# A change to a kernel

A Trainium2 kernel in Tile. Each change is traced through the code before it is run; then its result is given, and at the end why.

## The inputs

From the reference program:

~~~python
kernel_name = 'mk_adaln_d1_jaxref_r4_a8c630'
_drawn_inputs = setup_inputs
def setup_inputs(seed: int=0):
    np.random.seed(seed)
    _w = jnp.asarray
    def _L0_attn_setup():
        import jax, jax.numpy as jnp
        import numpy as np
        B, S, DIM = (2, 512, 256)
        H, DH = (16, 64)
        WIN = 128
        key = jax.random.key(seed)
        k1, k2, k3 = jax.random.split(key, 3)
        x = jax.random.normal(k1, (B, S, DIM), dtype=jnp.float32)
        Wqkv = jax.random.normal(k2, (DIM, 3 * H * DH), dtype=jnp.float32) * DIM ** (-0.5)
        Wout = jax.random.normal(k3, (H * DH, DIM), dtype=jnp.float32) * (H * DH) ** (-0.5)
        return {'x': x, 'Wqkv': Wqkv, 'Wout': Wout}
    _L0_attn_in = _L0_attn_setup()
    def _L0_ffn_setup():
        import math
        import jax, jax.numpy as jnp
        import numpy as np
        B, L, D, FF, E, K = (4, 512, 256, 1024, 8, 2)
        CAPACITY_FACTOR = 1.25
        T = B * L
        CAP = math.ceil(CAPACITY_FACTOR * T * K / E)
        key = jax.random.key(seed)
        ks = jax.random.split(key, 7)
        return {'h': jax.random.normal(ks[0], (B, L, D), dtype=jnp.float32), 'gate_w': 0.02 * jax.random.normal(ks[1], (E, D), dtype=jnp.float32), 'gate_b': jnp.zeros((E,), dtype=jnp.float32), 'W1': 0.02 * jax.random.normal(ks[2], (E, D, FF), dtype=jnp.float32), 'b1': jnp.zeros((E, FF), dtype=jnp.float32), 'W2': 0.02 * jax.random.normal(ks[3], (E, FF, D), dtype=jnp.float32), 'b2': jnp.zeros((E, D), dtype=jnp.float32)}
    _L0_ffn_in = _L0_ffn_setup()
    _L0_c = _w((lambda *s: np.random.randn(*s).astype(np.float32) * 0.05)(2, 256))
    _L0_wmod = _w((lambda *s: np.random.randn(*s).astype(np.float32) * 0.05)(256, 6 * 256) * 256 ** (-0.5))
    _d = {'L0_attn_x': _L0_attn_in['x'], 'L0_attn_Wqkv': _L0_attn_in['Wqkv'], 'L0_attn_Wout': _L0_attn_in['Wout'], 'L0_ffn_gate_w': _L0_ffn_in['gate_w'], 'L0_ffn_gate_b': _L0_ffn_in['gate_b'], 'L0_ffn_W1': _L0_ffn_in['W1'], 'L0_ffn_b1': _L0_ffn_in['b1'], 'L0_ffn_W2': _L0_ffn_in['W2'], 'L0_ffn_b2': _L0_ffn_in['b2'], 'L0_c': _L0_c, 'L0_wmod': _L0_wmod}
    _x0 = _d['L0_attn_x']
    _d['L0_attn_x'] = jax.random.normal(jax.random.fold_in(jax.random.key(seed), 1), (2, 2048, 256), dtype=_x0.dtype)
    del _x0
    return _d
def setup_inputs(seed=0):
    import zlib
    import numpy as np
    out = dict(_drawn_inputs(seed))
    spreads = {'L0_ffn_gate_b': (0.0, 0.8), 'L0_ffn_b1': (0.0, 0.8), 'L0_ffn_b2': (0.0, 0.8)}
    factors = {'L0_ffn_gate_w': 5.811, 'L0_ffn_W1': 7.522, 'L0_ffn_W2': 6.024}
    for name, (base, spread) in spreads.items():
        noise = np.random.default_rng([zlib.crc32(name.encode()), seed]).standard_normal(out[name].shape)
        drawn = base * np.exp(spread * noise) if base else spread * noise
        out[name] = jnp.asarray(drawn.astype(out[name].dtype))
    for name, factor in factors.items():
        out[name] = (out[name] * factor).astype(out[name].dtype)
    return out
~~~

## The kernel

This version passes the check below. Parts that the changes do not touch are left out, as marked.

~~~python
from contextlib import ExitStack
import concourse.bass as bass
import concourse.tile as tile
from concourse import mybir
from concourse._compat import with_exitstack
from concourse.masks import make_identity
FP = mybir.dt.float32
FR = mybir.dt.float32r
I32 = mybir.dt.int32
AF = mybir.ActivationFunctionType
ALU = mybir.AluOpType
AX = mybir.AxisListType
PSUM = bass.MemoryType.PSUM
DRAM = bass.MemoryType.DRAM
P = 128
EPS = 1e-5
MASKED = -1e30
LOG_TINY = -87.33654
BIG = 3.0e38
@with_exitstack
def adaln_block_kernel(
    ctx: ExitStack,
# ... lines 23 to 35 left out
):
    nc = tc.nc
    B, S, D = x.shape
    DH = 64
    H = wqkv.shape[1] // 3 // DH
    HD = H * DH
    E, _, FF = w1.shape
    CAP = 640
    KC = 2
    BUF = KC * CAP
    NSLOT = E * BUF
    T = B * S
    NT = T // P
    ND = D // P
    NP = H // 2
    NF = FF // P
    NB = BUF // P
    SBT = 2
    NG = NT // SBT
    GPB = S // P // SBT
    TS = SBT * P
    EARLY = 4 * P
    WIDE = 6
    QSCALE = DH ** -0.5
    ROW = D + 2 + B * E
    TOK = D
    WGT = D + 2
    xf = x.rearrange("b s d -> (b s) d")
    of = out.rearrange("b s d -> (b s) d")
    dram = ctx.enter_context(tc.tile_pool(name="dram", bufs=1, space=DRAM))
    xbuf = dram.tile([NSLOT, ROW], FP, name="xbuf", tag="xbuf")
    const = ctx.enter_context(tc.tile_pool(name="const", bufs=1))
    bigw = ctx.enter_context(tc.tile_pool(name="bigw", bufs=1))
    stage = ctx.enter_context(tc.tile_pool(name="stage", bufs=2))
    ring = {}
    def bank(name, shape=(P, 512)):
        return ring["pool"].tile(list(shape), FP, tag="ring", name=name, bufs=ring["bufs"])
    ident = const.tile([P, P], FP, name="ident")
    gbr = const.tile([P, B, D], FP, name="gbr")
    rowd = dram.tile([B, 4, D], FP, name="rowd", tag="rowd")
    b1T = const.tile([P, E * NF], FP, name="b1T")
    tri = const.tile([P, P], FP, name="tri")
    ones = const.tile([P, P], FP, name="ones")
    gwT = const.tile([P, ND, E], FP, name="gwT")
    gbias = const.tile([P, E], FP, name="gbias")
    rev = const.tile([P, E], FP, name="rev")
    pref = const.tile([P, NT + 1, KC, E], FP, name="pref")
    tokid = const.tile([P, NT], I32, name="tokid")
    shift = const.tile([P, 2], FP, name="shift")
    fill = const.tile([P, E], I32, name="fill")
    eps = const.tile([P, SBT], FP, name="eps")
    mhalf = const.tile([P, SBT], FP, name="mhalf")
    xp = ctx.enter_context(tc.tile_pool(name="xp", bufs=3))
    cl = ctx.enter_context(tc.tile_pool(name="close", bufs=2))
    small = ctx.enter_context(tc.tile_pool(name="small", bufs=3))
    rows = {}
    def load_rows(b):
        rows["at"] = cl.tile([P, 3, D], FP, tag="rows", name=f"rows_{b}", bufs=1)
        nc.sync.dma_start(
            out=rows["at"].rearrange("p i d -> p (i d)"),
            in_=rowd[b : b + 1, 0:3, :].rearrange("a i d -> a (i d)").to_broadcast([P, 3 * D]),
        )
    def split(hi, lo, raw, scale=None, eng=nc.vector, keep=False):
        if scale is None:
            parts = [nc.scalar.copy(hi, raw), eng.tensor_tensor(lo, raw, hi, ALU.subtract)]
            for p in parts if keep else ():
                tc.keep_in_program_order(p)
        else:
            nc.scalar.mul(hi, raw, scale)
            nc.vector.scalar_tensor_tensor(lo, raw, scale, hi, ALU.mult, ALU.subtract)
    def load(src, shape, name, pool=stage):
        raw = pool.tile(shape, FP, tag="raw", name=f"raw_{name}", bufs=2)
        nc.sync.dma_start(out=raw, in_=src)
        return raw
    def load_split(hi, lo, src, shape, name, scale=None, pool=stage, eng=nc.vector):
        split(hi, lo, load(src, shape, name, pool), scale, eng)
    class Expert:
        def __init__(self, e):
            self.e, self.w, self.raws, self.pieces = e, None, {}, self.steps()
        def parts(self):
            if self.w is None:
                tag = ("big", "odd")[self.e % 2]
                self.w = bigw.tile(
                    [P, 2, ND * FF + NF * D], FR, tag=tag, name=f"we_{self.e}", bufs=1
                )
            return (
                self.w[:, :, 0 : ND * FF].rearrange("p a (k f) -> p a k f", k=ND),
                self.w[:, :, ND * FF :].rearrange("p a (k d) -> p a k d", k=NF),
            )
        def get(self, i):
            e, s = self.e, slice(i % 2 * FF // 2, (i % 2 + 1) * FF // 2)
            if i < 2:
                src, shape = w1[e, :, s].rearrange("(k p) f -> p k f", p=P), [P, ND, FF // 2]
            else:
                src, shape = w2[e, s, :].rearrange("(k p) d -> p k d", p=P), [P, NF // 2, D]
            self.raws[i] = load(src, shape, f"w_{e}_{i}")
        def use(self, i):
            wa, wb = self.parts()
            if i < 2:
                s = slice(i * FF // 2, (i + 1) * FF // 2)
                hi, lo = wa[:, 0, :, s], wa[:, 1, :, s]
            else:
                s = slice((i - 2) * NF // 2, (i - 1) * NF // 2)
                hi, lo = wb[:, 0, s, :], wb[:, 1, s, :]
            split(hi, lo, self.raws.pop(i), keep=self.e > 1)
        def steps(self):
            ahead = 2 if self.e < 2 else 0
            for i in range(ahead):
                self.get(i)
            if ahead:
                yield
            for i in range(4):
                if not ahead:
                    self.get(i)
                self.use(i)
                if ahead and i + ahead < 4:
                    self.get(i + ahead)
                yield
    attn = ExitStack()
    aw = attn.enter_context(tc.tile_pool(name="attn_w", bufs=1))
    wq = bigw.tile([P, 2, ND, 3 * HD], FR, tag="big", name="wq")
    wo = aw.tile([P, 2, NP, D], FR, name="wo")
    after = aw.tile([P, P], FP, name="after")
    within = aw.tile([P, P], I32, name="within")
    kr = bigw.tile([P, 2, NP, 2 * SBT, P], FR, tag="odd", name="kr")
    cols = aw.tile([P, 2, ND, B], FP, name="cols")
    def load_x(g):
        xg = xp.tile([P, SBT, D], FP, tag="x", name=f"x_{g}")
        nc.sync.dma_start(
            out=xg, in_=xf[g * TS : (g + 1) * TS, :].rearrange("(t p) d -> p t d", p=P)
        )
        return xg
    wk = attn.enter_context(tc.tile_pool(name="work", bufs=2, reuse_waits="tile"))
    psa = attn.enter_context(tc.tile_pool(name="psa", bufs=2, space=PSUM, reuse_waits="tile"))
    ring.update(pool=psa, bufs=6)
    def norm_stats(src, name):
        mv = small.tile([P, SBT, 2], FP, tag="mv", name=f"mv_{name}")
        for t in range(SBT):
            st = small.tile([P, 6], FP, tag="st", name=f"st_{name}_{t}")
            nc.vector.bn_stats(st, src[:, t, :])
            nc.vector.bn_aggr(mv[:, t, :], st)
        ve = small.tile([P, SBT], FP, tag="ve", name=f"ve_{name}")
        nc.gpsimd.tensor_tensor(ve, mv[:, :, 1], eps, ALU.add)
        rs = small.tile([P, SBT], FP, tag="rs", name=f"rs_{name}")
        nc.gpsimd.tensor_tensor(rs, ve, mhalf, ALU.pow)
        return mv, rs
    def passes(out_, pairs, start=True, stop=True, **kw):
        last = len(pairs) - 1
        for n, ((ah, al), (bh, bl)) in enumerate(pairs):
            for i, (a, b) in enumerate(((ah, bh), (ah, bl), (al, bh))):
                nc.tensor.matmul(
                    out=out_, lhsT=a, rhs=b,
                    start=start and n == 0 and i == 0,
                    stop=stop and n == last and i == 2, **kw,
                )
    qs, vs, xs, hs = {}, {}, {}, {}
    def norm(g):
        b = g // GPB
        xg = xs[g]
        mv, rs = norm_stats(xg, f"a{g}")
        yield
        z = wk.tile([P, SBT, D], FP, tag="t2", name=f"z_{g}")
        for t in range(SBT):
            nc.vector.tensor_scalar(
                z[:, t, :], xg[:, t, :], mv[:, t, 0:1], rs[:, t : t + 1],
                ALU.subtract, ALU.mult,
            )
        yield
        tp = bank(f"tp_h{g}")
        for k in range(ND):
            for t in range(SBT):
                nc.tensor.transpose(
                    tp[:, k * TS + t * P : k * TS + (t + 1) * P], z[:, t, k * P : (k + 1) * P], ident
                )
        hT = wk.tile([P, ND, TS], FP, tag="t2", name=f"hT_{g}")
        for k in range(ND):
            nc.vector.tensor_scalar(
                hT[:, k, :], tp[:, k * TS : (k + 1) * TS],
                cols[:, 1, k, b : b + 1], cols[:, 0, k, b : b + 1], ALU.mult, ALU.add,
            )
        yield
        hh = wk.tile([P, ND, TS], FR, tag="hh", name=f"hh_{g}")
        hl = wk.tile([P, ND, TS], FR, tag="hl", name=f"hl_{g}")
        nc.scalar.copy(hh, hT)
        yield
        nc.vector.tensor_tensor(hl, hT, hh, ALU.subtract)
        hs[g] = (hh, hl)
        yield
    def project_qk(g, p2, i):
        hh, hl = hs[g]
        slot = (g % 2) * SBT
        pq = bank(f"pq_{g}_{p2}_{i}")
        for j in range(2):
            f = slice(i * HD + (2 * p2 + j) * P, i * HD + (2 * p2 + j + 1) * P)
            passes(
                pq[:, j * TS : (j + 1) * TS],
                [
                    ((wq[:, 0, k, f], wq[:, 1, k, f]), (hh[:, k, :], hl[:, k, :]))
                    for k in range(ND)
                ],
            )
        if i == 0:
            qh = wk.tile([P, 2, TS], FR, tag="qh", name=f"qh_{g}_{p2}")
            ql = wk.tile([P, 2, TS], FR, tag="ql", name=f"ql_{g}_{p2}")
            qs[g, p2] = (qh, ql)
            src, dh, dl = pq.rearrange("p (j t) -> p j t", j=2), qh, ql
        else:
            src = pq.rearrange("p (j t n) -> p j t n", j=2, t=SBT)
            dh, dl = (kr[:, n, 2 * p2 : 2 * p2 + 2, slot : slot + SBT, :] for n in range(2))
        return dh, dl, src
    def part(dh, dl, src):
        nc.scalar.copy(dh, src)
        nc.vector.tensor_tensor(dl, src, dh, ALU.subtract)
    def project_v(g, t, hf):
        hh, hl = hs[g]
        pv = bank(f"pv_{g}_{t}_{hf}")
        f = slice(2 * HD + hf * 512, 2 * HD + (hf + 1) * 512)
        passes(
            pv,
            [
                (
                    (hh[:, k, t * P : (t + 1) * P], hl[:, k, t * P : (t + 1) * P]),
                    (wq[:, 0, k, f], wq[:, 1, k, f]),
                )
                for k in range(ND)
            ],
        )
        v = wl.tile([P, 512], FP, tag=f"v{t}{hf}", name=f"v_{g}_{t}_{hf}", bufs=1 + t)
        nc.scalar.copy(v, pv)
        vs[g, t, hf] = v
    first = norm(0)
    with tc.tile_pool(name="setup", bufs=1) as sp:
        cr = sp.tile([B * ND, P], FP, name="cr")
        nc.sync.dma_start(out=cr, in_=c.rearrange("b (k p) -> (b k) p", p=P))
        xs[0] = load_x(0)
        wm = sp.tile([P, ND, 6 * D], FP, name="wm")
        wmv = wmod.rearrange("(k p) f -> p k f", p=P)
        nc.sync.dma_start(out=wm[:, :, 0 : 2 * D], in_=wmv[:, :, 0 : 2 * D])
        gw = sp.tile([E, D], FP, name="gw")
        nc.scalar.dma_start(out=gw, in_=gate_w)
        b1r = sp.tile([E * NF, P], FP, name="b1r")
        nc.scalar.dma_start(out=b1r, in_=b1.rearrange("e (k p) -> (e k) p", p=P))
        nc.scalar.dma_start(
            out=gbias, in_=gate_b.rearrange("(a e) -> a e", a=1).to_broadcast([P, E])
        )
        make_identity(nc, ident)
        nc.gpsimd.memset(ones, 1.0)
        nc.gpsimd.affine_select(
            out=tri, in_=ones, pattern=[[1, P]], compare_op=ALU.is_gt, fill=0.0,
            base=0, channel_multiplier=-1,
        )
        zero = sp.tile([P, P], FP, name="zero")
        nc.gpsimd.memset(zero, 0.0)
        nc.gpsimd.affine_select(
            out=after, in_=zero, pattern=[[-1, P]],
            compare_op=ALU.is_ge, fill=MASKED, base=0, channel_multiplier=1,
        )
        wf = sp.tile([P, P], FP, name="wf")
        nc.gpsimd.affine_select(
            out=wf, in_=ones, pattern=[[1, P]], compare_op=ALU.is_gt, fill=0.0,
            base=0, channel_multiplier=-1,
        )
        nc.vector.tensor_copy(within, wf)
        irev = sp.tile([P, E], I32, name="irev")
        nc.gpsimd.iota(irev, pattern=[[-P, E]], base=E * P, channel_multiplier=0)
        nc.vector.tensor_copy(rev, irev)
        nc.gpsimd.iota(tokid, pattern=[[P, NT]], base=0, channel_multiplier=1)
        nc.vector.memset(pref[:, 0, :, :], 0.0)
        nc.vector.memset(eps, EPS)
        nc.vector.memset(mhalf, -0.5)
        next(first)
        sg = sp.tile([B * ND, P], FP, name="sg")
        nc.scalar.activation(sg, cr, AF.Exp, scale=-1.0)
        nc.vector.tensor_scalar(sg, sg, 1.0, None, ALU.add)
        nc.vector.reciprocal(sg, sg)
        nc.vector.tensor_tensor(sg, sg, cr, ALU.mult)
        tp = bank("tp_c")
        nc.tensor.transpose(tp[:, 0 : B * ND], sg, ident[0 : B * ND, 0 : B * ND])
        scT = sp.tile([P, B, ND], FP, name="scT")
        nc.vector.tensor_copy(scT.rearrange("p b k -> p (b k)"), tp[:, 0 : B * ND])
        mc = bank("mod_cols")
# ... lines 317 to 329 left out
        nc.vector.tensor_scalar(
            colf[:, ND * B : 2 * ND * B], mc[:, ND * B : 2 * ND * B], 1.0, None, ALU.add
        )
        for _ in first:
            pass
        for i in range(2):
            for j in range(3):
                f = slice(j * HD + i * HD // 2, j * HD + (i + 1) * HD // 2)
                load_split(
                    wq[:, 0, :, f], wq[:, 1, :, f], wqkv[:, f].rearrange("(k p) f -> p k f", p=P),
                    [P, ND, HD // 2], f"wq{i}_{j}", QSCALE if j == 0 else None,
                    pool=sp if (3 * i + j) % 2 else stage,
                    eng=nc.gpsimd if j == 1 or (i, j) == (0, 2) else nc.vector,
                )
        nc.sync.dma_start(out=wm[:, :, 2 * D :], in_=wmv[:, :, 2 * D :])
        for i in range(2):
            s = slice(i * NP // 2, (i + 1) * NP // 2)
            load_split(
                wo[:, 0, s, :], wo[:, 1, s, :],
                wout[i * HD // 2 : (i + 1) * HD // 2, :].rearrange("(k p) d -> p k d", p=P),
                [P, NP // 2, D], f"wo{i}", pool=stage if i else sp,
                eng=nc.gpsimd if i else nc.vector,
            )
        part(*project_qk(0, 0, 0))
        tp = bank("tp_g")
        for k in range(ND):
# ... lines 356 to 362 left out
        wide4 = sp.tile([B, 4, D], FP, name="wide4")
        sgn = sp.tile([B, D], FP, name="sgn")
        mag = sp.tile([B, D], FP, name="mag")
        for g in range(2):
# ... lines 367 to 376 left out
            nc.vector.tensor_scalar(sgn, gate, 0.0, 2.0, ALU.is_ge, ALU.mult)
            nc.vector.tensor_scalar(sgn, sgn, -1.0, None, ALU.add)
            nc.vector.tensor_tensor(mag, gate, sgn, ALU.mult)
            nc.vector.scalar_tensor_tensor(
# ... lines 381 to 384 left out
            else:
                nc.vector.tensor_scalar(wide4[:, 2, :], plain, 1.0, None, ALU.add)
        nc.sync.dma_start(out=rowd, in_=wide4)
        load_rows(0)
# ... lines 389 to 391 left out
        blank = stage.tile([P, ROW], FP, tag="raw", name="blank")
        nc.gpsimd.memset(blank, 0.0)
        nc.gpsimd.memset(blank[:, TOK : TOK + 1].bitcast(I32), 2 * T)
    def clear(i):
        for r0 in range(i * BUF, (i + 1) * BUF, CAP):
            tc.keep_in_program_order(
                nc.scalar.dma_start(
                    out=xbuf[r0 : r0 + CAP, :].rearrange("(p n) d -> p n d", p=P),
                    in_=blank.rearrange("p (a d) -> p a d", a=1).to_broadcast([P, CAP // P, ROW]),
                )
            )
    wl = attn.enter_context(tc.tile_pool(name="work_late", bufs=2, reuse_waits="tile"))
    early = attn.enter_context(tc.tile_pool(name="early", bufs=1, reuse_waits="tile"))
    def key_blocks(g, t):
        own = (g % 2) * SBT + t
        before = (own - 1) % (2 * SBT)
        if before < own:
            return slice(before, own + 1), 0
        return slice(own, before + 1, before - own), 1
    scs, pms, mxs, dens, pTs, avs = {}, {}, {}, {}, {}, {}
    def scores(g, hp):
        first = g % GPB == 0
        qh, ql = (a[:, hp % 2, :] for a in qs[g, hp // 2])
        sc = [bank(f"sc_{g}_{hp}_{h}", (P, SBT, 2 * P)) for h in range(2)]
        for t in range(SBT):
            blk, bef = key_blocks(g, t)
            lo = P if first and t == 0 else 0
            if lo:
                blk = slice(blk.start, blk.start + 1) if bef else slice(blk.stop - 1, blk.stop)
            for i in range(3):
                for h in range(2):
                    r = slice(h * DH, (h + 1) * DH)
                    q = (qh, qh, ql)[i]
                    nc.tensor.matmul(
                        out=sc[h][:, t, lo:],
# ... lines 427 to 431 left out
    def pack(g, hp):
        sc = scs.pop((g, hp))
        pm = wk.tile([P, 2, SBT, P], FP, tag="pm", name=f"pm_{g}_{hp}", bufs=4)
        first = g % GPB == 0
        for h in range(2):
            blocks = sc[h].rearrange("p t (n k) -> p (t n) k", n=2)
            if first:
                nc.vector.tensor_tensor(pm[:, h, 0, :], blocks[:, 1, :], after, ALU.add)
                ts, own, before = slice(1, 2), slice(3, 4), slice(2, 3)
            elif key_blocks(g, 0)[1]:
                ts, own, before = slice(0, 2), slice(0, 4, 3), slice(1, 3)
            else:
                ts, own, before = slice(0, 2), slice(1, 4, 2), slice(0, 4, 2)
            n = ts.stop - ts.start
            nc.scalar.copy(pm[:, h, ts, :], blocks[:, own, :])
            nc.vector.copy_predicated(
                pm[:, h, ts, :],
                within.rearrange("p (a k) -> p a k", a=1).to_broadcast([P, n, P]),
                blocks[:, before, :],
            )
        pms[g, hp] = pm
    def maximum(g, hp):
        mx = small.tile([P, 2, SBT], FP, tag="mx", name=f"mx_{g}_{hp}")
        nc.vector.tensor_reduce(
            mx.rearrange("p h t -> p (h t)"), pms[g, hp].rearrange("p h t k -> p (h t) k"), AX.X,
            ALU.max, negate=True,
        )
        mxs[g, hp] = mx
    def exps(g, hp, tiles):
        pm, mx = pms[g, hp], mxs[g, hp]
        if (g, hp) not in dens:
            dens[g, hp] = small.tile([P, 2, SBT], FP, tag="den", name=f"den_{g}_{hp}", bufs=4)
        den = dens[g, hp]
        for i in tiles:
            h, t = divmod(i, SBT)
            nc.scalar.activation(
                pm[:, h, t, :], pm[:, h, t, :], AF.Exp, bias=mx[:, h, t : t + 1],
                accum_out=den[:, h, t : t + 1],
            )
    def normalize(g, hp):
        pm, den = pms[g, hp], dens.pop((g, hp))
        rd = small.tile([P, 2, SBT], FP, tag="rd", name=f"rd_{g}_{hp}")
        nc.vector.reciprocal(rd, den)
        pmv = pm.rearrange("p h t k -> p (h t) k")
        nc.gpsimd.tensor_tensor(
            pmv, pmv,
            rd.rearrange("p h (t a) -> p (h t) a", a=1).to_broadcast([P, 2 * SBT, P]),
            ALU.mult,
        )
    tps = {}
    def turn(g, hp):
        pm = pms.pop((g, hp))
        tp = bank(f"tp_{g}_{hp}", (P, 2, SBT, P))
        for h in range(2):
            for t in range(SBT):
                nc.tensor.transpose(tp[:, h, t, :], pm[:, h, t, :], ident)
        tps[g, hp] = tp
    def unpack(g, hp):
        t0 = 1 if g % GPB == 0 else 0
        n = SBT - t0
        pT = wl.tile([P, 2, SBT, 2, P], FP, tag="pT", name=f"pT_{g}_{hp}")
        own = pT[:, :, :, 1, :]
        nc.scalar.copy(own, tps.pop((g, hp)))
        nc.gpsimd.affine_select(
            out=pT[:, :, t0:, 0, :], in_=own[:, :, t0:, :], pattern=[[0, 2], [0, n], [-1, P]],
            compare_op=ALU.is_gt, fill=0.0, base=0, channel_multiplier=1,
        )
        nc.gpsimd.affine_select(
            out=own, in_=own, pattern=[[0, 2], [0, SBT], [1, P]], compare_op=ALU.is_ge, fill=0.0,
            base=0, channel_multiplier=-1,
        )
        pTs[g, hp] = pT.rearrange("p h t b k -> p h (t b k)")
    def values(g, hp):
        pT = pTs.pop((g, hp))
        nm = f"{g}_{hp}"
        av = bank(f"av_{nm}", (P, TS))
        hf = hp // (NP // 2)
        f0 = (hp % (NP // 2)) * P
        parts = [(vs[g, 0, hf], P, 3 * P, 0), (vs[g, 1, hf], 3 * P, 4 * P, P)]
        if g % GPB:
            parts.append((vs[g - 1, 1, hf], 0, P, 0))
        for n, (v, lo, hi, q0) in enumerate(parts):
            for h in range(2):
                nc.tensor.matmul(
                    out=av[h * DH : (h + 1) * DH, q0 : q0 + hi - lo],
                    lhsT=v[:, f0 + h * DH : f0 + (h + 1) * DH],
                    rhs=pT[:, h, lo:hi],
                    start=(n == 0), stop=(n == len(parts) - 1), skip_group_check=True,
                )
        ah = wl.tile([P, TS], FR, tag="ah", name=f"ah_{nm}")
        al = wl.tile([P, TS], FR, tag="al", name=f"al_{nm}")
        avs[g, hp] = (ah, al)
        part(ah, al, av)
    pos = {}
    placed = []
    def out_project(g, hp):
        ah, al = avs.pop((g, hp))
        if hp == 0:
            pos[g] = psa.tile([P, SBT, D], FP, tag="po", name=f"po_{g}")
        for t in range(SBT):
            s = slice(t * P, (t + 1) * P)
            passes(
                pos[g][:, t, :],
                [((ah[:, s], al[:, s]), (wo[:, 0, hp, :], wo[:, 1, hp, :]))],
                start=(hp == 0 and t == 0), stop=(hp == NP - 1), skip_group_check=True,
            )
    def close(g):
        b = g // GPB
        j0 = g * SBT
        late = g >= NG - 2
        adder = nc.vector if late else nc.gpsimd
        po, xg = pos.pop(g), xs.pop(g)
        def wide2(a):
            return a.rearrange("p (t d) -> p t d", t=1).to_broadcast([P, SBT, D])
        h2 = cl.tile([P, SBT, ROW], FP, tag="h2", name=f"h2_{g}")
        hd = h2[:, :, 0:D]
        nc.vector.tensor_tensor(hd, po, wide2(rows["at"][:, 0, :]), ALU.mult)
        nc.vector.tensor_tensor(xg, xg, hd, ALU.add)
        nc.sync.dma_start(
            out=of[g * TS : (g + 1) * TS, :].rearrange("(t p) d -> p t d", p=P), in_=xg
        )
        yield
        mv, rs = norm_stats(xg, f"f{g}")
        yield
        for t in range(SBT):
            nc.vector.tensor_scalar(
                h2[:, t, 0:D], xg[:, t, :], mv[:, t, 0:1], rs[:, t : t + 1],
                ALU.subtract, ALU.mult,
            )
        adder.tensor_tensor(hd, hd, wide2(rows["at"][:, 2, :]), ALU.mult)
        adder.tensor_tensor(hd, hd, wide2(rows["at"][:, 1, :]), ALU.add)
        nc.gpsimd.memset(h2[:, :, D:ROW], 0.0)
        nc.gpsimd.tensor_copy(
            h2[:, :, TOK : TOK + 1].bitcast(I32),
            tokid[:, j0 : j0 + SBT].rearrange("p (t a) -> p t a", a=1),
        )
        if g % GPB == GPB - 1 and b + 1 < B:
            load_rows(b + 1)
        yield
        tp = bank(f"tp_f{g}")
        for t in range(SBT):
            for k in range(ND):
                o = t * ND + k
                nc.tensor.transpose(tp[:, o * P : (o + 1) * P], h2[:, t, k * P : (k + 1) * P], ident)
        h2T = cl.tile([P, SBT * ND, P], FP, tag="h2T", name=f"h2T_{g}", bufs=1)
        nc.scalar.copy(h2T.rearrange("p o t -> p (o t)"), tp)
        yield
        pl = bank(f"pl_{g}")
        for t in range(SBT):
            for k in range(ND):
                nc.tensor.matmul(
                    out=pl[:, t * E : (t + 1) * E], lhsT=h2T[:, t * ND + k, :], rhs=gwT[:, k, :],
                    start=(k == 0), stop=(k == ND - 1),
                )
        lg = small.tile([P, SBT, E], FP, tag="lg", name=f"lg_{g}")
        nc.vector.tensor_tensor(
            lg, pl[:, 0 : SBT * E].rearrange("p (t e) -> p t e", t=SBT),
            gbias.rearrange("p (a e) -> p a e", a=1).to_broadcast([P, SBT, E]), ALU.add,
        )
        def tile3(name):
            return small.tile([P, SBT, E], FP, tag=name, name=f"{name}_{g}", bufs=2)
        def tile2(name, n=SBT):
            return small.tile([P, n], FP, tag=name, name=f"{name}_{g}", bufs=2)
        def wide(a):
            return a.rearrange("p (t a) -> p t a", a=1).to_broadcast([P, SBT, E])
# ... lines 597 to 600 left out
        nc.vector.tensor_tensor(d, lg, wide(top), ALU.subtract)
        nc.vector.tensor_scalar(d, d, LOG_TINY, None, ALU.max)
        yield
        ex = tile3("ex")
        nc.scalar.activation(ex, d, AF.Exp)
        oh = small.tile([P, SBT, KC, E], FP, tag="oh", name=f"oh_{g}")
        pick = small.tile([P, SBT, KC], FP, tag="pick", name=f"pick_{g}")
        for k in range(KC):
# ... lines 609 to 612 left out
            nc.vector.tensor_tensor(cand, cand, revb, ALU.mult)
            first = tile2("first")
            nc.vector.tensor_reduce(first, cand, AX.X, ALU.max)
            nc.vector.tensor_copy(pick[:, :, k], first)
            nc.vector.tensor_tensor(oh[:, :, k, :], revb, wide(first), ALU.is_equal)
            if k + 1 < KC:
                gone = tile3("gone")
                nc.vector.tensor_scalar(gone, oh[:, :, k, :], MASKED, None, ALU.mult)
                nc.vector.tensor_tensor(d, d, gone, ALU.add)
                yield
# ... lines 623 to 630 left out
        def totals(j, o):
            nc.tensor.matmul(
                out=cnt[:, o : o + KC * E], lhsT=ones,
                rhs=pref[:, j, :, :].rearrange("p k e -> p (k e)"), start=True, stop=True,
            )
            both = small.tile([P, KC, E], FP, tag="both", name=f"both_{g}_{o}", bufs=2)
            nc.vector.tensor_scalar(
                both.rearrange("p k e -> p (k e)"), cnt[:, o : o + KC * E], float(CAP), None, ALU.min
            )
            total = small.tile([P, E], FP, tag="total", name=f"total_{g}_{o}", bufs=2)
            nc.vector.tensor_tensor(total, both[:, 0, :], both[:, 1, :], ALU.add)
            return total
        if late:
            e = g - (NG - 2)
            total = totals(j0, n)
            nc.vector.tensor_scalar(
                shift[:, e : e + 1], total[:, e : e + 1], -1.0, float(EARLY), ALU.mult, ALU.add
            )
            nc.vector.tensor_scalar(shift[:, e : e + 1], shift[:, e : e + 1], 0.0, None, ALU.max)
        nc.tensor.matmul(out=cnt[:, 0:n], lhsT=tri, rhs=ohf, start=True, stop=False)
        nc.tensor.matmul(
# ... lines 652 to 665 left out
        def own(counts, name):
            mine = small.tile([P, SBT, KC, E], FP, tag="mine", name=f"{name}_mine_{g}", bufs=2)
            nc.vector.tensor_tensor(mine, counts, oh, ALU.mult)
            r = tile2(name, SBT * KC)
            nc.vector.tensor_reduce(r, mine.rearrange("p t k e -> p (t k) e"), AX.X, ALU.add)
            return r
        kept = small.tile([P, SBT, KC, E], FP, tag="kept", name=f"kept_{g}", bufs=2)
        nc.vector.tensor_scalar(
            kept.rearrange("p t k e -> p (t k e)"), cnt[:, 0:n], float(CAP), None, ALU.min
        )
        both = tile3("all")
# ... lines 677 to 684 left out
        rows_of = NSLOT
        if late:
            rows_of = NSLOT - EARLY
            for e in range(g - (NG - 2) + 1):
                sel = tile2("sel", SBT * KC)
                nc.vector.tensor_scalar(
# ... lines 691 to 693 left out
        slot = tile2("slot", SBT * KC)
        nc.vector.scalar_tensor_tensor(slot, pk, float(NB), pos_, ALU.mult, ALU.subtract)
        sslot = small.tile([P, SBT * KC], I32, tag="sslot", name=f"sslot_{g}")
        nc.vector.scalar_tensor_tensor(sslot, over, -1.0, slot, ALU.add, ALU.add)
        for t in range(SBT):
            for k in range(KC):
                put = nc.gpsimd.indirect_dma_start(
                    out=xbuf[0:rows_of, :],
                    out_offset=bass.IndirectOffsetOnAxis(
                        ap=sslot[:, t * KC + k : t * KC + k + 1], axis=0
                    ),
                    in_=h2[:, t, :],
                    in_offset=None,
                    bounds_check=rows_of - 1,
                    oob_is_err=False,
# ... lines 709 to 711 left out
                placed.append(put)
        if g == NG - 1:
            total = totals(NT, n)
            nc.vector.tensor_tensor(total[:, 0:2], total[:, 0:2], shift, ALU.add)
            nc.vector.tensor_copy(fill, total)
    LAG = 2
# ... lines 718 to 722 left out
    NI = len(items)
    xts, xTs, hms, yps, b2s = {}, {}, {}, {}, {}
    def narrow(q):
        return q > NI - NB // 2 + 1
    def load_b2(e):
        pool = mp if e else const
        b2s[e] = pool.tile([P, D], FP, tag="b2", name=f"b2_{e}")
        nc.sync.dma_start(out=b2s[e], in_=b2[e : e + 1, :].to_broadcast([P, D]))
    def load_slots(q, more=0):
        e, tiles = items[q]
        hi = items[q + more][1].stop
        m = hi - tiles.start
        if q < 2:
            xt = (cl if q else early).tile([P, m, ROW], FP, tag="xt", name=f"xt_{q}", bufs=1)
        else:
            w = WIDE if m > 4 or not more else 4
            xt = mp.tile([P, w, ROW], FP, tag=f"xt{w}", name=f"xt_{q}", bufs=1 if w == 4 else 2)
        r0 = (E - e) * BUF - hi * P
        nc.sync.dma_start(
            out=xt[:, 0:m, :], in_=xbuf[r0 : r0 + m * P, :].rearrange("(n p) d -> p n d", p=P)
        )
        for i in range(q, q + more + 1):
            t = items[i][1]
            xts[i] = xt[:, hi - t.stop : hi - t.start, :]
    def turn_slots(q, n0):
        tiles = items[q][1]
        if n0 == 0:
            w = len(tiles)
            if q and (w > 2 or items[q - 1][0] in (1, E - 1) and items[q - 1][1].start == 0):
                w = WIDE
            xTs[q] = [
                (mp if q else early).tile([P, ND, w * P], FR, tag=f"xT{i}{w}", name=f"xT{i}_{q}")
                for i in range(2)
            ]
        m = min(2, len(tiles) - n0)
        if m <= 0:
            return
        tp = bank(f"tp_x{q}_{n0}")
        tpv = tp.rearrange("p (d s) -> p d s", d=ND)
        for n in range(m):
            for d in range(ND):
                turned = nc.tensor.transpose(
                    tpv[:, d, n * P : (n + 1) * P], xts[q][:, n0 + n, d * P : (d + 1) * P], ident
                )
                if q > 6:
                    tc.keep_in_program_order(turned)
        s = slice(n0 * P, (n0 + m) * P)
        split(xTs[q][0][:, :, s], xTs[q][1][:, :, s], tpv[:, :, 0 : m * P])
    def first_layer(q, f):
        e, tiles = items[q]
        wa = experts[e].parts()[0]
        xh, xl = xTs[q]
        bias = b1T[:, e * NF + f : e * NF + f + 1]
        W = len(tiles) * P
        pool, w, bufs = (mp, WIDE * P, 1) if q else (early, W, 1)
        per = w // W
        if f % per == 0:
            first_layer.at = [
                pool.tile([P, w], FR, tag=f"hm{i}", name=f"hm{i}_{q}_{f}", bufs=2 + bufs)
# ... lines 782 to 785 left out
        r = pool.tile([P, w], FP, tag="r", name=f"r_{q}_{f}", bufs=1)
        nw = (W + 511) // 512
        for i in range(nw):
            s = slice(i * W // nw, (i + 1) * W // nw)
            if q:
                ph = pm_.tile([P, 512], FP, tag="ph", name=f"ph_{q}_{f}_{i}", bufs=3)
# ... lines 792 to 808 left out
    def second_layer(q, f, only=None):
        e, tiles = items[q]
        wb = experts[e].parts()[1]
        hh, hl = hms[q, f]
        two = 1 if narrow(q) else 2
        if q not in yps:
            if q:
                yps[q] = [
                    pm_.tile([P, 2, D], FP, tag=f"y{i}", name=f"y{i}_{q}")
                    for i in range((len(tiles) + two - 1) // two)
                ]
            else:
                yps[q] = [psa.tile([P, 2, D], FP, tag="po", name="y0")]
        for n in range(len(tiles)):
            if only is not None and n != only:
                continue
            s = slice(n * P, (n + 1) * P)
            passes(
                yps[q][n // two][:, n % two, :],
                [((hh[:, s], hl[:, s]), (wb[:, 0, f, :], wb[:, 1, f, :]))],
                start=(f == 0 and n % two == 0), stop=(f == NF - 1), skip_group_check=True,
            )
    scales = {}
    def scale_of(q, n):
        o = WGT + items[q][0]
        pool = mp if q else early
        gw_ = pool.tile([P, D], FP, tag="gw", name=f"gw_{q}_{n}", bufs=6 if q else 1)
        wt = [xts[q][:, n, o + b * E : o + b * E + 1] for b in range(B)]
        tc.keep_in_program_order(nc.scalar.mul(gw_, gbr[:, 0, :], wt[0]))
        nc.vector.scalar_tensor_tensor(gw_, gbr[:, 1, :], wt[1], gw_, ALU.mult, ALU.add)
        tok = pool.tile([P, 1], I32, tag="tok", name=f"tok_{q}_{n}", bufs=7 if q else 1)
        nc.gpsimd.tensor_copy(tok, xts[q][:, n, TOK : TOK + 1].bitcast(I32))
        return gw_, tok
    given = {}
    ready = []
    def results(q, n0, m):
        e = items[q][0]
        two = 1 if narrow(q) else 2
        if q:
            ys = mp.tile([P, 2, D], FP, tag="ys", name=f"ys_{q}_{n0}", bufs=4)
        else:
            ys = early.tile([P, 2, D], FP, tag="ys", name=f"ys_{q}_{n0}")
        nc.vector.tensor_tensor(
            ys[:, 0:m, :], yps[q][n0 // two][:, 0:m, :],
            b2s[e].rearrange("p (a d) -> p a d", a=1).to_broadcast([P, m, D]), ALU.add,
        )
        ready.extend((q, n0 + i, ys[:, i, :]) for i in range(m))
    def give():
        for q, n, y in ready:
            gw_, tok = scales.pop((q, n)) if q else scale_of(q, n)
            (nc.vector if items[q][0] == E - 1 else nc.gpsimd).tensor_tensor(y, y, gw_, ALU.mult)
            add = nc.gpsimd.indirect_dma_start(
                out=of,
                out_offset=bass.IndirectOffsetOnAxis(
                    ap=tok[:, 0:1], axis=0
                ),
                in_=y,
                in_offset=None,
                bounds_check=T - 1,
                oob_is_err=False,
                compute_op=ALU.add,
            )
            ins = add.ins
            for other in given.get(q, ()):
                tc.declare_no_dep(ins, other, reason="different rows")
            given.setdefault(q, []).append(ins)
        ready.clear()
    NU = NG * NP
    NW = NU // 2
    VALUES = [[(0, 0)], [(1, 0)], [(0, 1)], [(1, 1)]]
    LAST_VALUES = [[(0, 0)], [(1, 0)], [(0, 1), (1, 1)], []]
    NORM = ["0B", "1A", "1H", "2A", "2B"]
    CLOSE = ["0H", "1A", "1B", "2H", "3H", "4A", "4B", "5H", "6A", "6C"]
    LATE = {
        NG - 3: ["0H", "1A", "1B", "2B", "2H", "3A", "3B", "3H", "3C", "3C"],
        NG - 2: ["0H", "1A", "1B", "2A", "2H", "2C", "3A", "3B", "3M", "3C"],
        NG - 1: ["0H"],
    }
    places = {}
    def place(work, w, at):
        for a in at:
            places.setdefault((w + int(a[0]), a[1]), []).append(work)
    for g in range(NG):
        if g:
            place(norm(g), (g - 1) * (NP // 2), NORM)
        last = close(g)
        place(last, g * (NP // 2) + 6, LATE.get(g, CLOSE))
    def layers(q):
        for f in range(NF + LAG):
            if f < NF:
                first_layer(q, f)
            if f >= LAG:
                second_layer(q, f - LAG)
            n = f - 6 if q == 1 else f
            if q and 0 <= n < len(items[q][1]):
                scales[q, n] = scale_of(q, n)
            yield
        for n0 in range(0, len(items[q][1]), 2):
            results(q, n0, 2)
    def first_item():
        load_b2(0)
        load_slots(0)
        yield
        turn_slots(0, 0)
        yield
        yield from layers(0)
    experts = {e: Expert(e) for e in range(2)}
    first = first_item()
    place(experts[0].pieces, NW - 4, ["0A", "3A", "3B", "3C", "4A"])
    place(experts[1].pieces, NW, ["0B", "1A", "1C", "2A", "2C"])
    place(first, NW - 2, ["0A", *"2M 2H 2C 3A 3B 3M 3C 4A 4B".split()])
    def go(w, at):
        for work in places.pop((w, at), ()):
            next(work, None)
    def pair(w):
        return [divmod(u, NP) for u in (2 * w, 2 * w + 1)] if 0 <= w < NW else [None, None]
    def iteration(w):
        g, p2 = divmod(w, NP // 2)
        if p2 == NP // 2 - 1 and g + 2 < NG:
            xs[g + 2] = load_x(g + 2)
        for i in range(2 * w - 2, 2 * w):
            if 0 <= i < E:
                clear(i)
        new, old, turned, done = pair(w), pair(w - 1), pair(w - 2), pair(w - 3)
        g1, p1 = divmod(w + 1, NP // 2)
        if turned[0]:
            turn(*turned[0])
            unpack(*turned[0])
        if old[0]:
            normalize(*old[0])
        go(w, "A")
        if w + 1 < NW:
            q = project_qk(g1, p1, 0)
        if old[1]:
            exps(*old[1], [0])
        if w + 1 < NW:
            part(*q)
        if turned[1]:
            turn(*turned[1])
        if old[1]:
            exps(*old[1], [1, 2])
        if turned[1]:
            unpack(*turned[1])
        if old[1]:
            exps(*old[1], [3])
        go(w, "B")
        if w + 1 < NW:
            k = project_qk(g1, p1, 1)
        if old[1]:
            normalize(*old[1])
        if w + 1 < NW:
            part(*k)
        if done[0]:
            out_project(*done[0])
        if w < NW:
            for a in VALUES[p2] if g + 1 < NG else LAST_VALUES[p2]:
                project_v(g, *a)
        go(w, "M")
        if done[1]:
            out_project(*done[1])
        go(w, "H")
        go(w, "C")
        for u in new:
            if u:
                scores(*u)
        if new[0]:
            pack(*new[0])
            maximum(*new[0])
            pack(*new[1])
        if turned[0]:
            values(*turned[0])
        if new[0]:
            maximum(*new[1])
            exps(*new[0], [0, 1])
        if turned[1]:
            values(*turned[1])
        if new[0]:
            exps(*new[0], [2, 3])
    part(*project_qk(0, 0, 1))
    everything = {mybir.EngineType.PE, mybir.EngineType.Activation, mybir.EngineType.DVE, mybir.EngineType.Pool}
    order = tc.manual_schedule(engines=everything)
    order.__enter__()
    for w in range(NW + 3):
        iteration(w)
    next(last)
    next(first)
    next(last)
    next(first)
    next(first, None)
    give()
    attn.close()
    mp = ctx.enter_context(tc.tile_pool(name="moe", bufs=2, reuse_waits="tile"))
    pm_ = ctx.enter_context(tc.tile_pool(name="pmoe", bufs=1, space=PSUM, reuse_waits="tile"))
    ring.update(pool=pm_, bufs=2)
    load_slots(1)
    load_slots(5)
    load_b2(1)
    turn_slots(1, 0)
    second = layers(1)
    for f in range(NF + LAG + 1):
        next(last, None)
        next(second, None)
        if f in (6, 8):
            turn_slots(5, f - 6)
    load_slots(2, 2)
    load_slots(6, 2)
    third = layers(5)
    for f in range(NF + LAG + 1):
        next(third, None)
        if f == 0:
            give()
        if f == 6:
            turn_slots(2, 0)
    order.__exit__(None, None, None)
    def item(q, steps):
        m = len(items[q][1])
        for f in range(NF + (0 if narrow(q) else LAG)):
            if f < NF:
                first_layer(q, f)
            for step in steps.get(f, ()):
                step()
            if f >= LAG and not narrow(q):
                second_layer(q, f - LAG)
            n = f - 1 if q > 1 else f - 5
            if 0 <= n < m:
                scales[q, n] = scale_of(q, n)
        if narrow(q):
            for n in range(m):
                for f in range(NF):
                    second_layer(q, f, n)
                results(q, n, 1)
                give()
        else:
            for n0 in range(0, m, 2):
                results(q, n0, min(2, m - n0))
            give()
    def do(f, *a):
        return lambda: f(*a)
    def start_expert(e):
        if e < E and e not in experts:
            experts[e] = Expert(e)
            load_b2(e)
    def piece(e):
        start_expert(e)
        if e < E:
            next(experts[e].pieces, None)
    def fills():
        _, v = nc.values_load_multi_w_load_instructions(
            fill[0:1, 0:E], min_val=0, max_val=BUF
        )
        filled.extend(v)
    def further(q):
        e, tiles = items[q]
        with tc.If(filled[e] > tiles.start * P):
            more = q + 1 < NI and items[q + 1][0] == e
            item(q, {3: [do(turn_slots, q + 1, 0)]} if more else {})
            if more:
                further(q + 1)
# ... lines 1067 to 1088 left out
_INS = [
# ... lines 1090 to 1092 left out
def kernel(**inputs):
# ... lines 1094 to 1098 left out
    for name in _INS:
        a = _np.ascontiguousarray(inputs[name])
        arrays[f"in_{name}_dram"] = a
        args.append(
            nc.dram_tensor(f"in_{name}_dram", a.shape, mybir.dt.from_np(a.dtype), kind="ExternalInput").ap()
        )
    shape = arrays["in_L0_attn_x_dram"].shape
    args.append(nc.dram_tensor("out_0_dram", shape, FP, kind="ExternalOutput").ap())
# ... lines 1107 to 1111 left out
~~~

## The check

Each version is built for the chip and then run in the instruction-level simulator with its race detector on. The run must end, and the outputs must be finite and agree with the reference within bounds. A version can fail by a data race, a semaphore race, a deadlock, NaN or inf, wrong values, a read of memory that it has not written, or a refusal by the build. The simulator fills memory that was never written with NaN and refuses most reads of bytes that still belong to an earlier tile. Tile gives a tile its slot at its first write; tiles of one tag take their slots in the order in which the code first writes them, while other ready work may be reordered; a deadlock over slots is found when the kernel is built.

## Change 1, to the kernel above

~~~diff
--- before.py
+++ after.py
@@ -235,8 +235,8 @@
                 ],
             )
         if i == 0:
-            qh = wk.tile([P, 2, TS], FR, tag="qh", name=f"qh_{g}_{p2}")
-            ql = wk.tile([P, 2, TS], FR, tag="ql", name=f"ql_{g}_{p2}")
+            qh = wk.tile([P, 2, TS], FR, tag="qh", name=f"qh_{g}_{p2}", bufs=3)
+            ql = wk.tile([P, 2, TS], FR, tag="ql", name=f"ql_{g}_{p2}", bufs=3)
             qs[g, p2] = (qh, ql)
             src, dh, dl = pq.rearrange("p (j t) -> p j t", j=2), qh, ql
         else:
@@ -260,7 +260,7 @@
                 for k in range(ND)
             ],
         )
-        v = wl.tile([P, 512], FP, tag=f"v{t}{hf}", name=f"v_{g}_{t}_{hf}", bufs=1 + t)
+        v = wl.tile([P, 512], FP, tag=f"v{t}{hf}", name=f"v_{g}_{t}_{hf}", bufs=1 + (t or hf))
         nc.scalar.copy(v, pv)
         vs[g, t, hf] = v
     first = norm(0)
@@ -539,7 +539,7 @@
         b = g // GPB
         j0 = g * SBT
         late = g >= NG - 2
-        adder = nc.vector if late else nc.gpsimd
+        adder = nc.vector if g == NG - 1 else nc.gpsimd
         po, xg = pos.pop(g), xs.pop(g)
         def wide2(a):
             return a.rearrange("p (t d) -> p t d", t=1).to_broadcast([P, SBT, D])
@@ -876,12 +876,12 @@
     NU = NG * NP
     NW = NU // 2
     VALUES = [[(0, 0)], [(1, 0)], [(0, 1)], [(1, 1)]]
-    LAST_VALUES = [[(0, 0)], [(1, 0)], [(0, 1), (1, 1)], []]
+    LAST_VALUES = [[(0, 0), (1, 0)], [(0, 1), (1, 1)], [], []]
     NORM = ["0B", "1A", "1H", "2A", "2B"]
     CLOSE = ["0H", "1A", "1B", "2H", "3H", "4A", "4B", "5H", "6A", "6C"]
     LATE = {
         NG - 3: ["0H", "1A", "1B", "2B", "2H", "3A", "3B", "3H", "3C", "3C"],
-        NG - 2: ["0H", "1A", "1B", "2A", "2H", "2C", "3A", "3B", "3M", "3C"],
+        NG - 2: ["0H", "1A", "1B", "2B", "2H", "2C", "3A", "3B", "3M", "3C"],
         NG - 1: ["0H"],
     }
     places = {}
@@ -914,9 +914,9 @@
         yield from layers(0)
     experts = {e: Expert(e) for e in range(2)}
     first = first_item()
-    place(experts[0].pieces, NW - 4, ["0A", "3A", "3B", "3C", "4A"])
-    place(experts[1].pieces, NW, ["0B", "1A", "1C", "2A", "2C"])
-    place(first, NW - 2, ["0A", *"2M 2H 2C 3A 3B 3M 3C 4A 4B".split()])
+    place(experts[0].pieces, NW - 4, "0A 1V 2B 2C 2V".split())
+    place(experts[1].pieces, NW - 1, "0B 1B 1C 2M 3A".split())
+    place(first, NW - 2, "0A 1H 1S 2B 2H 2V 3B 3H 3V 4A".split())
     def go(w, at):
         for work in places.pop((w, at), ()):
             next(work, None)
@@ -930,19 +930,20 @@
             if 0 <= i < E:
                 clear(i)
         new, old, turned, done = pair(w), pair(w - 1), pair(w - 2), pair(w - 3)
-        g1, p1 = divmod(w + 1, NP // 2)
+        ahead = [divmod(i, NP // 2) for i in range(w + 1, NW if w == NW - 3 else w + 2) if i < NW]
+        if w == NW - 2:
+            ahead = []
         if turned[0]:
             turn(*turned[0])
             unpack(*turned[0])
         if old[0]:
             normalize(*old[0])
         go(w, "A")
-        if w + 1 < NW:
-            q = project_qk(g1, p1, 0)
+        q = [project_qk(*a, 0) for a in ahead[:1]]
         if old[1]:
             exps(*old[1], [0])
-        if w + 1 < NW:
-            part(*q)
+        for a in q:
+            part(*a)
         if turned[1]:
             turn(*turned[1])
         if old[1]:
@@ -952,12 +953,14 @@
         if old[1]:
             exps(*old[1], [3])
         go(w, "B")
-        if w + 1 < NW:
-            k = project_qk(g1, p1, 1)
+        k = [project_qk(*a, 1) for a in ahead[:1]]
         if old[1]:
             normalize(*old[1])
-        if w + 1 < NW:
-            part(*k)
+        for a in k:
+            part(*a)
+        for a in ahead[1:]:
+            for i in range(2):
+                part(*project_qk(*a, i))
         if done[0]:
             out_project(*done[0])
         if w < NW:
@@ -975,6 +978,7 @@
             pack(*new[0])
             maximum(*new[0])
             pack(*new[1])
+        go(w, "S")
         if turned[0]:
             values(*turned[0])
         if new[0]:
@@ -984,6 +988,7 @@
             values(*turned[1])
         if new[0]:
             exps(*new[0], [2, 3])
+        go(w, "V")
     part(*project_qk(0, 0, 1))
     everything = {mybir.EngineType.PE, mybir.EngineType.Activation, mybir.EngineType.DVE, mybir.EngineType.Pool}
     order = tc.manual_schedule(engines=everything)
@@ -1006,8 +1011,8 @@
     turn_slots(1, 0)
     second = layers(1)
     for f in range(NF + LAG + 1):
+        next(second, None)
         next(last, None)
-        next(second, None)
         if f in (6, 8):
             turn_slots(5, f - 6)
     load_slots(2, 2)
~~~

### Trace

1. Hunks in order.
- `project_qk`: tags `qh`, `ql` in `wk` go from 2 to 3 slots.
- `project_v`: tag `v01` in `wl` goes from 1 to 2 slots; `v00` stays 1, `v10` and `v11` stay 2.
- `close`: the two adder ops on `hd` for g = 14 move from VectorE to GpSimd.
- `LAST_VALUES`: group 15 projects V earlier. `LATE[NG-2]`: one step of `close(14)` moves from 2A to 2B.
- `place`: new positions for `experts[0].pieces` (tag `big`, shared with `wq`), `experts[1].pieces` (tag `odd`, shared with `kr`) and `first`.
- `iteration`: `ahead` pulls one Q/K projection forward (`qs`, `kr`, ring banks); new hooks S and V.
- Tail loop: `next(second)` now precedes `next(last)`.

2. Constants. T = 4096, NT = 32, NG = 16, NP = 8, NU = 128, NW = 64, GPB = 8, NF = 8, LAG = 2. The loop runs w = 0..66. Four engines are under `manual_schedule`, so a slot whose previous holder is read later on the same engine gives a cycle.

3. `ahead`. w = 60: range(61, 62) gives (15,1). w = 61: range(62, 64) gives (15,2), (15,3). w = 62: empty. w = 63: i = 64 is filtered out. A middle trip, w = 30, gives (7,3) as before. At w = 61, `qs[15,1]` is still unread because `scores` comes later, so three `qh` tiles are live, and `bufs=3` holds them. K for (15,3) goes to `kr[:, n, 6:8, 2:4]`, since slot = 2. Group 13 last read that range in w = 55, and group 14 read block 3 as its preceding block in w = 59. Scores at w = 61 read head pairs 2 and 3 only, so nothing live is overwritten.

4. V slots. At w = 60, `v00` of group 15 is written as before. `v10` (2 slots) replaces that of group 13, last read by `values(14,3)` in w = 59. At w = 61, `v01` and `v11` of group 15 are written before H. `values(14,6)` and `values(14,7)` run at the end of w = 61 and read `vs[14,0,1]`, `vs[14,1,1]` and `vs[13,1,1]`. `v01` has 2 slots and holds groups 14 and 15. Does `v11` need three slots (13, 14, 15)? It has `bufs=1 + (t or hf)` = 1 + 1 = 2.

5. The `v11` timeline. `turned = pair(w - 2)`; at w = 61 this is pair(59) = divmod(118, 8), divmod(119, 8) = (14,6), (14,7). For these hf = 6 // 4 = 1. `if g % GPB: parts.append((vs[g - 1, 1, hf], 0, P, 0))` gives 14 % 8 = 6, so `vs[13,1,1]` is read. In w = 61, g = 15 and p2 = 1, and `g + 1 < NG` is false, so `LAST_VALUES[1]` = [(0,1), (1,1)] applies. `project_v(15,1,1)` therefore writes a third `v11` tile through `nc.scalar.copy(v, pv)` while those of groups 13 and 14 both have readers later in the same iteration. The passing code wrote (1,1) at p2 = 2, w = 62, after the last read of `vs[13,1,1]` at the end of w = 61. The same test on `v10` at w = 60: turned = pair(58) = (14,4), (14,5), hf = 1, so `vs[13,1,0]` is already free, which confirms step 4.

6. Does the wait close into a cycle? The ScalarE copy for `v_15_1_1` needs the slot of `v_13_1_1`. That slot frees only after the matmuls of both `values(14,6)` and `values(14,7)`.
- Between those two calls, `values(14,6)` ends in `part(ah, al, av)`, a ScalarE copy placed after the blocked copy in program order.
- `values(14,7)` needs `pT`, made by `unpack` earlier in w = 61, before the block. It also needs an `av` ring bank.
- On TensorE, before the values matmuls come `out_project(done[1])`, the H and C work, and `scores(15,2)`, `scores(15,3)`. The scores take ring banks, and so may the H and C work.
- Ring tiles in write order from the blocked one: `pv_15_1_1`, then any from H and C, four `sc` banks, `av_14_6`, `av_14_7`. The ring has 6 slots.
- `pv_15_1_1` is held until the blocked copy runs. The four `sc` banks are released by `pack`, whose `nc.scalar.copy(pm[:, h, ts, :], ...)` sits behind the blocked copy on ScalarE. The Trainium skill, page "PSUM — Partial Sum Buffer", states that the ScalarE queue is strict FIFO.
- `av_14_6` can take the sixth slot at best. It is released by `part`, again on ScalarE behind the block.
- `av_14_7` is the seventh live tile and finds no slot. Its matmuls never run, `v_13_1_1` is never released, and the copy never proceeds.

The cycle holds if ScalarE keeps program order, which `tc.manual_schedule(engines=everything)` requests, with `Activation` in the set. Could a reordering scheduler escape it? It could run the `pack` copies and the `part` copy of `av_14_6` ahead of the V copy; those write other tags (`pm`, `ah`), so only the manual order forbids it.

7. H and C work at w = 61. `close(14)` is based at 14·4 + 6 = 62, so it contributes nothing yet. `close(13)` is based at 58 and has 3H, 3C, 3C at w = 61. Any bank taken there (`cnt` is created in omitted lines) could at most make the shortage in step 6 worse.

8. Expert 0, tag `big`, 1 slot. 0A at w = 60 only loads raws 0 and 1. The first `use` is 1V, at the end of w = 61. The last `wq` reads are the projections in w = 61 before M, so the slot frees in order. The remaining uses fall at 62B, 62C, 62V. `first` does `load_slots` at 62A, `turn_slots` at 63H and `first_layer` f = 0 at 63S, all after the weights are written.

9. Expert 1, tag `odd`. Loads are at 63B; the raw slots were freed by `use(2)` at 62C and `use(3)` at 62V. The first write is at 64B, after the last `scores` read of `kr` in w = 63. The order is sound.

10. Steps of `first`. It has 2 + 10 yields plus the results. Ten are placed, as against ten before, and three `next(first)` calls follow the loop, so the count matches. `load_slots(0)` stays at 62A. `second_layer(0, 0)` is step 5, at 64H, and takes a `po` slot of 2. `po_14` is read at 62H and `po_15` is written at 63 (done = pair(60)), so `y0` has a free slot.

11. Adder and space. `hd` and `rows` are in SBUF, so GpSimd may use them. Growth per partition: `qh` and `ql` 2 KiB each (2·256·4 bytes), `v01` 2 KiB, 6 KiB in all. The total cannot be formed because tiles in `close` are left out; an overflow is possible but not shown.

12. Tail swap. `second` and `last` touch different tiles; of the two only `last` takes banks from the ring, now 2 slots. A bank that `close(15)` holds across a yield is unaffected by the `ph`-tagged work of `layers(1)`. These come after the point of step 6 in any case.

13. Weighing. The `v11` overcommit at w = 61, with ScalarE in program order and seven ring tiles needed against six slots, is a slot cycle that the build should report as a deadlock. An SBUF overflow from the 6 KiB growth ranks below it as only possible. The forecast is a deadlock found at build.

Verdict before the run: it deadlocks (chance of passing: 5 in 100).

### Result

The version deadlocked.

~~~text
DeadlockException: Deadlock detected!
Tile raw_w_0_2_11552 (needed by I-11553, InstDMACopy from kernel.py::108) is waiting for a slot of tag 'raw' of pool 'stage' (bufs=2); all of that tag's slots are held by raw_w_0_0_11100, raw_w_0_1_11102.
Tile v_15_1_1_11431 (needed by I-11432, InstTensorCopy from kernel.py::264) is waiting for a slot of tag 'v11' of pool 'work_late' (bufs=2); all of that tag's slots are held by v_13_1_1_10249, v_14_1_1_10988.
Tile av_14_7_11536 (needed by I-11537, InstMatmult from kernel.py::515) is waiting for a slot of tag 'ring' of pool 'psa' (bufs=6); all of that tag's slots are held by av_14_6_11520, pv_15_1_1_11424, sc_15_2_0_11480, sc_15_2_1_11481, sc_15_3_0_11494, sc_15_3_1_11495.
If the tiles on a line above must be live at the same time, raise bufs= for their tag or give some of them another tag.
  line 1112, in kernel: with tile.TileContext(nc, schedule_with_timeline_sim=True) as tc:
~~~

## Trying a fix

Step 6 already found this fault: `v_15_1_1` waits while `v_13_1_1` and `v_14_1_1` hold the two `v11` slots, and `av_14_7` finds all six `ring` slots held. The `raw_w_0_2` wait is its consequence. One way out is to place the projection after `values(14,7)` and before expert 0 overwrites `wq` at V.

~~~diff
--- before.py
+++ after.py
@@ -877,5 +877,5 @@
     NW = NU // 2
     VALUES = [[(0, 0)], [(1, 0)], [(0, 1)], [(1, 1)]]
-    LAST_VALUES = [[(0, 0), (1, 0)], [(0, 1), (1, 1)], [], []]
+    LAST_VALUES = [[(0, 0), (1, 0)], [(0, 1)], [], []]
     NORM = ["0B", "1A", "1H", "2A", "2B"]
     CLOSE = ["0H", "1A", "1B", "2H", "3H", "4A", "4B", "5H", "6A", "6C"]
@@ -989,4 +989,6 @@
         if new[0]:
             exps(*new[0], [2, 3])
+        if w == NW - 3:
+            project_v(g, 1, 1)
         go(w, "V")
     part(*project_qk(0, 0, 1))
~~~

At w = 61 the last readers of `v_13_1_1` now precede the copy on ScalarE, and `pack` and `part` release their banks first. The last `wq` read still precedes the first write of `we_0`, and `values(15,4)` needs the new tile only at w = 64. No SBUF is added, unlike a third `v11` slot. A fault in the other moved steps or a space overflow could still show, but their printed orders count out soundly. Chance of passing: 86 in 100.

The patched version passed the check.

The run, made in the simulator and not on a chip, confirms that the projection placed after `values(14,7)` breaks the slot cycle. The patch cures the fault and gives up only the placing of `project_v(15, 1, 1)` before M at w = 61. `bufs=3` for `v11` would break the cycle too, at a cost of 2 KiB, and whether that fits was not tried.

## Why change 1 failed

The check's rule decides the case: a tile gets its slot at its first write, and a deadlock over slots is found at build. In a manually ordered region, one of a tag's slots must therefore be free before a write on which the release of every slot still held depends in program order. Before the change, group 15 wrote its `v11` tile at w = 62, after the last read of group 13's at the end of w = 61.

On a chip. The build stops while the instructions are being ordered, so no program exists and nothing reaches a chip.

The trace in hindsight. Steps 5 and 6 decided the case, and they hold. Step 6 assumed that `manual_schedule` keeps ScalarE in program order, and the message bears that out.

Step 7 rested on left-out lines; the message shows no further bank among the ring holders. Steps 11 and 12 rested on left-out parts of `close`. The possible overflow from 6 KiB of growth is settled: the patched version keeps the same tiles and builds. It also keeps the moves checked in steps 3, 9, 10 and 12. Step 8 is wrong in one particular: `load_slots` at 62A comes before the uses at 62B, 62C and 62V, so not all three calls come after the weights are written. This does no harm, because `load_slots` reads no weights and `first_layer` at 63S follows the last `use`. In the patched version the last `wq` read comes after M at w = 61, just before the first `use` at 1V.

To carry over. When a producer is moved earlier in a manually ordered pipeline, count the live tiles of each tag it writes at the new position, including those read again by the next group. If the count exceeds `bufs`, check whether the last reader of the oldest tile waits, directly or through other slots or data, for anything that comes behind the blocked write in its engine's program order.
